# A change to a kernel

A Trainium2 kernel in raw Bass. Each change is traced through the code before it is run; then its result is given, and at the end why.

## The inputs

From the reference program:

~~~python
kernel_name = 'mk_gnn_preln_d2_gnn_r8_703ef8'
~~~

The reference program's inputs, by name, type and shape:

~~~text
x: float32 [6250, 256]
src: int32 [106250]
dst: int32 [106250]
edge_weight: float32 [106250]
L0_gnn_ln6_g: float32 [256]
L0_gnn_ln6_b: float32 [256]
L0_gnn_W6: float32 [256, 256]
L0_gnn_b6: float32 [256]
L0_gnn_ln7_g: float32 [256]
L0_gnn_ln7_b: float32 [256]
L0_gnn_W7: float32 [256, 256]
L0_gnn_b7: float32 [256]
L0_gnn_Wp: float32 [256, 256]
L0_gnn_bp: float32 [256]
L1_gnn_gat_W: float32 [256, 256]
L1_gnn_att_src: float32 [4, 64]
L1_gnn_att_dst: float32 [4, 64]
L1_gnn_gat_bias: float32 [256]
L1_gnn_prelu1_a: float32 [256]
L1_gnn_Wq: float32 [256, 256]
L1_gnn_bq: float32 [256]
L1_gnn_Wk: float32 [256, 256]
L1_gnn_bk: float32 [256]
L1_gnn_Wv: float32 [256, 256]
L1_gnn_bv: float32 [256]
L1_gnn_Wskip: float32 [256, 256]
L1_gnn_bskip: float32 [256]
L1_gnn_prelu2_a: float32 [256]
~~~

## The kernel

This version passes the check below. Parts that the changes do not touch are left out, as marked.

~~~python
from contextlib import ExitStack
import concourse.bass as bass
from concourse import mybir
F32 = mybir.dt.float32
I32 = mybir.dt.int32
I16 = mybir.dt.int16
ALU = mybir.AluOpType
ACT = mybir.ActivationFunctionType
P = 128
N = 6250
E = 106250
D = 256
# ... lines 13 to 18 left out
NT = -(-N // P)
NP = NT * P
NW = NP + P
ROW = 260
RW = D + 1
AGW = 264
AW = D + 3
SLOTS = P + 32
UW = 16
GW = UW * P
NGW = NC // UW
NBW = 4
# ... lines 31 to 48 left out
    def chain(self, ins):
        self.k += 1
        ins.then_inc(self.sem, 1)
        self.eng.wait_ge(self.sem, self.base + self.k)
        return ins
# ... lines 54 to 76 left out
def first_layer(nc, m, a):
    TB = 4
    NTB = NGW // TB
    B = 16
    A = SLOTS // B
    LB = 7
    NLB = NT // LB
    CW = D + 1
    LD, ST, KN = 16, 32, 10
    NH = NBW * UW
# ... lines 87 to 89 left out
    with ExitStack() as c:
        tag = "g1_"
        sb = lambda n, s, d=F32: c.enter_context(nc.sbuf_tensor(tag + n, s, d))
        sem = semaphores(nc, c, tag)
        psb = lambda n: c.enter_context(nc.psum_tensor(tag + n, [P, 512], F32))
# ... lines 95 to 100 left out
        a_, o1r, o2, w6r = sb("a", [P, D]), sb("o1", [P, RW]), sb("o2", [P, D]), sb("w6r", [P, 2, D])
        nb, lt = w6r[:, 0, :], w6r[:, 1, :]
        crep = o2[:].rearrange("p (k n) -> p k n", k=2)
        o1, td, base6 = o1r[:, 0:D], sb("td", [P, 1]), sb("base6", [P, D])
        st1, mv1, sd1, rd = sb("st1", [P, 6]), sb("mv1", [P, 2]), sb("sd1", [P, 1]), sb("rd", [P, 1])
        gcol, ccol, c6w = sb("gcol", [P, 2]), sb("ccol", [P, 2]), sb("c6w", [P, D])
# ... lines 107 to 109 left out
        hsum, hsq, hvar = sb("hsum", [P, NT]), sb("hsq", [P, NT]), sb("hvar", [P, NT])
        facs, rinv = sb("facs", [P, NT, 3]), sb("rinv", [P, NT])
        sums = m.gq[0:TB * A, 0:NTB * TB * B].rearrange("p (t g b) -> p t g b", t=NTB, g=TB)
        part, al = sb("part", [NGW, SLOTS]), sb("al", [NGW, 2 * P])
        d0c, d0k, d0m, shm, blk, eb = (sb("d0c", [NGW, 1], I32), sb("d0k", [NGW, 3], I32), sb("d0m", [NGW, 3]), sb("shm", [NGW, 4]),
                                       sb("blk", [NGW, 1]), sb("eb", [NGW, NT + 1]))
        degT, deg, pos, dis = sb("degT", [NT, P]), sb("deg", [P, NT]), sb("pos", [P, NT]), sb("dis", [P, NT])
        srI, srF, shF, sr16 = sb("srI", [P, 2, NH], I32), sb("srF", [P, NH]), sb("shF", [P, NH]), sb("sr16", [NH, P], I16)
# ... lines 118 to 120 left out
        nww, baw, xbw = sb("nww", [1, NGW + 1]), sb("baw", [1, NGW + 1]), sb("xbw", [1, NGW + 1])
        relz, wxx = sb("relz", [P, UW]), sb("wxx", [P, UW])
        zrow = sb("zrow", [P, 2, AGW])
        dstR, loF, hiF = m.lastE[:].bitcast(I32), sb("loF", [P, NC]), sb("hiF", [P, NC])
        lo = m.mk[:, 0:2 * UW * TB * B].rearrange("p (r n) -> p r n", r=2)
        hi = m.mk[:, 2 * UW * TB * B:2 * UW * TB * (A + B)].rearrange("p (r n) -> p r n", r=2)
# ... lines 127 to 133 stand in the diff
        psX, ps, psT, psO = (psb(n) for n in ("psX", "ps", "psT", "psO"))
        psZ = psO[:, 0:2 * NGW].rearrange("p (j g) -> p j g", j=2)
        psD = psT[:, 128:128 + NGW]
        s_x = [sem(f"x{j}") for j in range(NLB)]
        s_t1 = [sem(f"t1{j}") for j in range(NLB)]
        s_g = [[sem(f"gath{b}{q}") for q in range(UW // QW)] for b in range(NBW)]
        s_sl = [sem(f"sl{b}") for b in range(NBW)]
        (s_set, s_var, s_sd, s_nm, s_nrm, s_sqr, s_fac, s_fsd, s_dl, s_ld, s_si, s_w, s_w6, s_sr, s_srt, s_sr16, s_srow, s_v, s_d0,
         s_rel, s_rel2, s_lo, s_hi, s_mm, s_sums, s_wst, s_part, s_ct, s_rr, s_tab, s_xo, s_xm, s_xq, s_accz, s_acc, s_ast, s_dg,
         s_al, s_mm2, s_sq, s_dis, s_col, s_lh, s_lk, s_lr, s_fill, s_fw, s_fp, s_z, s_z1, s_fin) = (sem(n) for n in (
             "set", "var", "sd", "nm", "nrm", "sqr", "fac", "fsd", "dl", "ld", "si", "w", "w6", "sr", "srt", "sr16", "srow", "v", "d0",
             "rel", "rel2", "lo", "hi", "mm", "sums", "wst", "part", "ct", "rr", "tab", "xo", "xm", "xq", "accz", "acc", "ast", "dg",
             "al", "mm2", "sq", "dis", "col", "lh", "lk", "lr", "fill", "fw", "fp", "z", "z1", "fin"))
# ... lines 147 to 150 left out
        rows = lambda t_: t_[0:NP, :].rearrange("(t p) n -> p t n", p=P)
        batch = lambda j: slice(j * LB, j * LB + LB)
        WLOADS = ((m.w7, "W7T"), (m.wp, "WpT"), (m.wv, "Wv"), (m.wsk, "Wskip"))
        NWL = len(WLOADS) + len(m.ROWS) + 1
        turned_of = lambda b: (oh[:].rearrange("p u e -> p (u e)"), m.mk[:, 0:UW * P])[b % 2]
        @block.gpsimd
        def _(pool):
            nc.gpsimd.memset(m.ones[:], 1.0)
            nc.gpsimd.memset(m.eps[:], LN_EPS)
            nc.gpsimd.memset(m.ident[:], 0.0).then_inc(s_set, 1)
# ... lines 161 to 168 left out
            nc.gpsimd.memset(zrow[:], 0.0).then_inc(s_set, 1)
# ... lines 170 to 175 left out
            for g in range(NGW):
# ... lines 177 to 180 left out
                if g == NBW:
                    pool.wait_ge(s_col, 16)
# ... lines 183 to 187 left out
            for u in range(EARLY2):
                pool.indirect_dma_start(m.gathered(D)[:, 0, u, :], None, m.t2, IOA(ap=m.srcI[:, u:u + 1], axis=0)).then_inc(m.ahead2[u // QW], 16)
        @block.sync
        def _(sp):
            with nc.allow_non_contiguous_dma(reason="first destination of each group"):
                sp.dma_start(d0w[0:1, 0:NGW], a["ends"][0:1, :, 0]).then_inc(s_dl, 16)
                sp.dma_start(d0c[:], a["ends"][0:1, :, 0].rearrange("a g -> g a")).then_inc(s_dl, 16)
            for j in range(1, NLB, 2):
                sp.dma_start(h[:, batch(j), 0:D], rows(a["x"])[:, batch(j), :]).then_inc(s_x[j], 16)
                if j == 1:
                    sp.dma_start(dstR, a["dst_cols"]).then_inc(s_ld, 16)
                    sp.dma_start(m.wF[:, 0:NC], a["w_cols"]).then_inc(s_ld, 16)
            sp.dma_start(m.srcI[:], a["src_cols"]).then_inc(s_si, 16)
            sp.wait_ge(s_set, 2)
            sp.dma_start(m.t1[NP:NW, :], zrow[:, 0, 0:AW]).then_inc(s_z1, 16)
            with nc.allow_non_contiguous_dma(reason="two vectors as columns"):
# ... lines 204 to 237 stand in the diff
                    sp.dma_start(m.wsum.rearrange("(t g a b) -> g a t b", g=TB, a=A, b=B)[gi],
# ... lines 239 to 256 stand in the diff
                sp.wait_ge(s_own, n * LD + LD)
                hold(m, sp)
            def store(n, start):
                sp.wait_ge(s_res, n + 1)
                sp.wait_ge(s_st, n * ST + ST)
                hold(m, sp)
                sp.dma_start(m.x1[bass.ds(start, P), :], o1r[:]).then_inc(s_st, 16)
                sp.dma_start(m.t2[bass.ds(start, P), :], o2[:]).then_inc(s_st, 16)
# ... lines 265 to 283 left out
            sp.dma_start(m.t2[bass.ds(last, P), :], o2[:]).then_inc(s_fin, 16)
            sp.dma_start(m.x1[bass.ds(last, P), :], o1r[:]).then_inc(s_st, 16)
# ... lines 286 to 288 left out
            sp.wait_ge(s_z, 16 * 9)
        @block.vector
        def _(dve):
# ... lines 292 to 310 left out
            def table():
# ... lines 312 to 314 left out
                y.chain(nc.vector.tensor_scalar(d0h[:], d0w[0:1, 0:NGW], 5, None, ALU.arith_shift_right))
                nc.vector.tensor_copy(d0f[:, 0, :], d0w[0:1, 0:NGW])
                nc.vector.tensor_scalar(d0f[:, 1, :], d0h[:], 2.0, None, ALU.mult).then_inc(s_d0, 1)
                y.chain(nc.vector.memset(zero[:], 0.0))
                y.chain(nc.vector.tensor_tensor(spw[0:1, 0:NGW], d0w[0:1, 1:NGW + 1], d0w[0:1, 0:NGW], ALU.subtract))
# ... lines 320 to 325 stand in the diff
                y.chain(nc.vector.tensor_scalar(nww[0:1, 0:NGW], exw[:], 1.0, None, ALU.add))
                y.chain(nc.vector.tensor_tensor_scan(inw[:], nww[0:1, 0:NGW], zero[0:1, 0:NGW], 0.0, ALU.add, ALU.add))
                y.chain(nc.vector.memset(baw[0:1, 0:1], 0.0))
                y.chain(nc.vector.tensor_copy(baw[0:1, 1:NGW + 1], inw[:]))
                y.chain(nc.vector.tensor_tensor_scan(inw[:], exw[:], zero[0:1, 0:NGW], 0.0, ALU.add, ALU.add))
# ... lines 331 to 337 left out
                y.chain(nc.vector.tensor_tensor(cw[:, 1:NGW + 1, 3], d0w[0:1, 1:NGW + 1], rew[0:1, 1:NGW + 1], ALU.subtract))
# ... lines 339 to 342 left out
                y.chain(nc.vector.memset(m.wF[:, NC:NC + UW], 0.0))
            def shifts():
                dve.wait_ge(s_set, 2)
                nc.vector.tensor_scalar(m.steps[:], m.iota[:, 0:NT], float(P), None, ALU.mult)
                y.chain(nc.vector.tensor_scalar(m.first[:], m.iota[:, 0:NT], 0.0, None, ALU.is_equal))
                y.chain(nc.vector.memset(d0c[0:1, :], 0))
                y.chain(nc.vector.tensor_scalar(d0k[:, 0:1], d0c[:], 7, None, ALU.arith_shift_right))
                y.chain(nc.vector.tensor_scalar(d0k[:, 1:2], d0c[:], P - 1, None, ALU.bitwise_and))
                y.chain(nc.vector.tensor_scalar(d0k[:, 2:3], d0c[:], 31, None, ALU.bitwise_and))
                y.chain(nc.vector.tensor_scalar(d0k[:, 1:2], d0k[:, 1:2], 5, None, ALU.arith_shift_right))
                y.chain(nc.vector.tensor_copy(d0m[:], d0k[:]))
                nc.vector.tensor_scalar(shm[:], m.iota[0:NGW, 0:4], d0m[:, 1:2], None, ALU.is_equal)
                y.chain(nc.vector.tensor_scalar(blk[:], d0m[:, 0:1], 1.0, None, ALU.add))
                y.chain(nc.vector.tensor_scalar(eb[:], m.iota[0:NGW, 0:NT + 1], blk[:, 0:1], None, ALU.is_equal))
                dve.wait_ge(s_rel2, 1)
                nc.vector.tensor_scalar(m.rcolW[:, 0:NGW], psD, m.iotap[:, 0:1], None, ALU.is_equal)
            grp = lambda t_: t_.rearrange("p (g u) -> p g u", u=UW)
            wide = lambda j: psZ[:, j].unsqueeze(2).broadcast_to([P, NGW, UW])
            def places():
# ... lines 362 to 365 left out
            def halves():
# ... lines 367 to 369 left out
            def high():
                y.chain(nc.vector.tensor_copy(hiF[:], dstR))
                y.chain(nc.vector.tensor_tensor(grp(hiF[:]), grp(hiF[:]), wide(1), ALU.subtract))
            def own_sources():
# ... lines 374 to 378 left out
            def extra_windows():
                dve.wait_ge(s_accz, 1)
                hold(m, dve)
                dve.sem_inc(s_tab, 1)
                total, = load_wide(nc, m, dve, NGW, ("xb",))
                hold(m, dve)
                with dve.If(total > 0):
                    with dve.Fori(0, NGW) as g:
                        d0, nwin, xb = load_wide(nc, m, dve, g, ("d0", "nwin", "xb"))
                        hold(m, dve)
                        with dve.If(nwin > 1):
                            with dve.Fori(1, nwin) as i:
                                e1 = xb + i
                                nc.vector.tensor_copy(wxx[:], m.wF[:, bass.ds(g * UW, UW)])
                                nc.vector.tensor_scalar(relz[:], m.relW[:, bass.ds(g * UW, UW)], m.steps[:, bass.ds(i, 1)], None,
                                                        ALU.subtract).then_inc(s_xo, 1)
                                dve.wait_ge(s_xo, e1 * 2 - 1)
                                hold(m, dve)
                                for u in range(UW):
                                    last = nc.vector.tensor_scalar(oh[:, u, :], m.iota[:], relz[:, u:u + 1], None, ALU.is_equal)
                                last.then_inc(s_xo, 1)
                                dve.wait_ge(s_xm, e1)
                                hold(m, dve)
                                to = acc[0:1, bass.ds(window_start(nc, d0, i), P)]
                                nc.vector.tensor_tensor(to, to, psX[0:1, 0:P], ALU.add).then_inc(s_xq, 1)
                                dve.wait_ge(s_xq, e1)
# ... lines 405 to 411 stand in the diff
            for j in range(1, NLB):
                stats(j)
                between[j - 1]()
# ... lines 415 to 425 stand in the diff
                if t >= 2:
                    dve.wait_ge(s_mm, t - 1)
                y.k += 1
                nc.vector.tensor_tensor(four(hi[:, t % 2], A), upto(A), each(hiF[:], A), ALU.is_equal).then_inc(s_v, 1)
# ... lines 430 to 442 stand in the diff
                dve.wait_ge(s_t1[j], 16)
            dve.wait_ge(s_sqr, 4)
            for b in range(NBW):
# ... lines 446 to 456 stand in the diff
            for k in range(4):
                last = nc.vector.scalar_tensor_tensor(al[:, k * 32:k * 32 + SLOTS], part[:], shm[:, k:k + 1],
                                                      al[:, k * 32:k * 32 + SLOTS], ALU.mult, ALU.add)
# ... lines 460 to 470 stand in the diff
            nc.vector.tensor_scalar(deg[:], deg[:], 1e-30, None, ALU.max).then_inc(s_sq, 1)
            dve.wait_ge(s_fsd, 1)
            y.chain(nc.vector.reciprocal(rinv[:], facs[:, :, 0]))
            dve.wait_ge(s_sq, 2)
            y.chain(nc.vector.reciprocal(dis[:], dis[:]))
            y.chain(nc.vector.tensor_tensor(facs[:, :, 2], dis[:], pos[:], ALU.mult))
            nc.vector.tensor_tensor(facs[:, :, 1], facs[:, :, 2], rinv[:], ALU.mult).then_inc(s_dis, 1)
            for b in range(NBW):
                for i in range(4):
# ... lines 480 to 483 left out
                    nc.vector.tensor_tensor(pick[:, b % 2, us], hot[:, b, us].unsqueeze(2).broadcast_to([P, UB, 2, NT]),
                                            psW[:, i, 0:UB * 2 * NT].rearrange("p (u t v) -> p u v t", v=2, t=NT),
# ... lines 486 to 497 left out
            dve.wait_ge(s_w, 16 * NWL)
            dve.sem_inc(s_fp, 1)
            z = Tally(dve, s_chain)
            def spread(k, w, t, b, q):
# ... lines 502 to 505 left out
                nc.vector.tensor_tensor(wx[:, us], m.wF[:, bass.ds(k * UW + q * QW, QW)], G[:, b, us, QC], ALU.mult).then_inc(s_wx, 1)
                dve.wait_ge(s_wx, w * 4 + q + 1)
                hold(m, dve)
                for u in range(q * QW, q * QW + QW):
                    nc.vector.tensor_scalar(oh[:, u, :], m.iota[:], relx[:, u:u + 1], wx[:, u:u + 1],
                                            ALU.is_equal, ALU.mult).then_inc(s_oh, 1)
# ... lines 512 to 558 left out
        def _(pe):
            pe.wait_ge(s_set, 2)
            pe.wait_ge(s_d0, 1)
            nc.tensor.matmul(psO[:, 0:2 * NGW], m.ones[0:1, :], d0f[:].rearrange("a j g -> a (j g)"), start=True, stop=True).then_inc(s_rel, 1)
            pe.wait_ge(s_d0, 2)
            nc.tensor.matmul(psD, m.ones[0:1, :], rewf[0:1, 0:NGW], start=True, stop=True).then_inc(s_rel2, 1)
# ... lines 565 to 568 left out
            with pe.If(total > 0):
                with pe.Fori(0, NGW) as g:
                    nwin, xb = load_wide(nc, m, pe, g, ("nwin", "xb"))
                    hold(m, pe)
                    with pe.If(nwin > 1):
                        with pe.Fori(1, nwin) as i:
# ... lines 575 to 577 left out
                            for u in range(UW):
                                last = nc.tensor.matmul(psX[0:1, 0:P], wxx[:, u:u + 1], oh[:, u, :],
# ... lines 580 to 582 left out
            for c_ in range(NCH):
                n_ = min(P, NC - c_ * P)
                to = psX[0:n_, c_ * P:c_ * P + P] if c_ < 4 else ps[0:n_, (c_ - 4) * P:(c_ - 3) * P]
                last = nc.tensor.transpose(to, m.relW[:, c_ * P:c_ * P + n_], m.ident[:])
            last.then_inc(s_ct, 1)
            pe.wait_ge(s_sr, 1)
            nc.tensor.transpose(psT[0:NH, 0:P], srF[:], m.ident[:]).then_inc(s_srt, 1)
            for t in range(NTB):
                pe.wait_ge(s_lo, t + 1)
                pe.wait_ge(s_hi, t + 1)
                to = psW[0:TB * A, t // 8, t % 8 * TB * B:(t % 8 + 1) * TB * B]
                for u in range(UW):
# ... lines 595 to 600 stand in the diff
                last = nc.tensor.matmul(psT[:, 0:D], m.ones[:], m.w6[:, k, :], start=(k == 0), stop=(k == 1))
            last.then_inc(s_fp, 1)
            pe.wait_ge(s_rr, 1)
# ... lines 604 to 614 stand in the diff
                pe.wait_ge(s_lh, b + 1)
                for i in range(4):
                    if b > 0:
                        pe.wait_ge(s_lr, b * 4 - 3 + i)
                    for u in range(i * UB, i * UB + UB):
                        last = nc.tensor.matmul(psW[:, i, u % UB * 2 * NT:(u % UB + 1) * 2 * NT], turned_of(b)[:, u * P:u * P + P],
                                                facs[:, :, 0:2], start=True, stop=True)
                    last.then_inc(s_lk, 1)
            def node_turn(n):
                pe.wait_ge(s_add, n + 1)
                hold(m, pe)
                nc.tensor.transpose(psT[:, 0:P], a_[:, 0:P], m.ident[:])
                nc.tensor.transpose(psT[:, P:2 * P], a_[:, P:2 * P], m.ident[:]).then_inc(s_turn, 1)
            def node_multiply(n):
                pe.wait_ge(s_lt, n + 1)
                hold(m, pe)
                nc.tensor.matmul(psO[:, 0:D], lt[:, 0:P], m.w6[:, 0, :], start=True, stop=False)
                nc.tensor.matmul(psO[:, 0:D], lt[:, P:2 * P], m.w6[:, 1, :], start=False, stop=True).then_inc(s_prod, 1)
# ... lines 633 to 660 left out
        def _(act):
            for j in range(0, NLB, 2):
                act.dma_start(h[:, batch(j), 0:D], rows(a["x"])[:, batch(j), :]).then_inc(s_x[j], 16)
# ... lines 664 to 674 left out
            def squares(j):
                act.wait_ge(s_nrm, j + 1)
                act.wait_ge(s_t1[j], 16)
                for t in range(j * LB, j * LB + LB):
                    last = nc.scalar.activation(h[:, t, 0:D], h[:, t, 0:D], ACT.Square, accum_out=hsq[:, t:t + 1])
                last.then_inc(s_sqr, 1)
            deviation(0)
            for j in range(NLB):
                act.wait_ge(s_nm, j + 1)
                normalise(j, range(0, LB - 2))
                if j + 1 < NLB:
                    deviation(j + 1)
                normalise(j, range(LB - 2, LB)).then_inc(s_nrm, 1)
            act.wait_ge(s_ct, 1)
            whole, over = NC // P, NC % P
            nc.scalar.activation(rr[:, 0:4, :].rearrange("p c e -> p (c e)"), psX[:], ACT.Copy)
            nc.scalar.activation(rr[:, 4:whole, :].rearrange("p c e -> p (c e)"), ps[:, 0:(whole - 4) * P], ACT.Copy)
            nc.scalar.activation(rr[0:over, whole, :], ps[0:over, (whole - 4) * P:(whole - 3) * P], ACT.Copy).then_inc(s_rr, 1)
            act.wait_ge(s_srt, 1)
# ... lines 694 to 699 stand in the diff
            nc.scalar.activation(dis[:], deg[:], ACT.Sqrt).then_inc(s_sq, 1)
            def node(n):
                act.wait_ge(s_turn, n + 1)
                hold(m, act)
                nc.scalar.activation(lt, psT[:, 0:D], ACT.Copy).then_inc(s_lt, 1)
                act.wait_ge(s_var1, n + 1)
# ... lines 706 to 709 left out
            with act.Fori(0, NGW) as k:
                nwin, past = load_pack(nc, m, act, k)
                base = past + k
                with act.Fori(0, nwin) as i:
# ... lines 714 to 717 left out
                    nc.scalar.activation(stage[:], ps[:, 0:CW], ACT.Copy).then_inc(s_ev, 1)
# ... lines 719 to 721 left out
def second_layer(nc, m, a_in):
    tag = "g2_"
    table, resid = m.t2, m.x1
    bias = m.row("b7")
    LD, ST, KN = 48, 32, 5
    with ExitStack() as c:
        sb = lambda n, s, d=F32: c.enter_context(nc.sbuf_tensor(tag + n, s, d))
        sem = semaphores(nc, c, tag)
        psb = lambda n: c.enter_context(nc.psum_tensor(tag + n, [P, 512], F32))
# ... lines 731 to 738 left out
        lt, t3 = sb("lt", [P, 3, D]), sb("t3", [P, AGW])
        st, mv, sd, rd = sb("st", [P, 6]), sb("mv", [P, 2]), sb("sd", [P, 1]), sb("rd", [P, 1])
        ps, psT, psO, psP, psG = (psb(n) for n in ("ps", "psT", "psO", "psP", "psG"))
# ... lines 742 to 752 left out
        s_ew, s_w, s_d0, s_rel, s_seg, s_pw, s_mst, s_mask, s_fin = (sem(n) for n in ("ew", "w", "d0", "rel", "seg", "pw", "mst", "mask", "fin"))
        WLOADS = ((gw, "gat_W"), (gwT, "gat_WT"), (att, "att"), (wqT, "WqT"), (wkb, "WkTb"))
        block = c.enter_context(nc.Block())
        @block.gpsimd
        def _(pool):
# ... lines 758 to 767 left out
            for u in range(EARLY3):
                pool.indirect_dma_start(m.gathered(AGW)[:, 0, u, :], None, m.t3, IOA(ap=m.srcI[:, u:u + 1], axis=0)).then_inc(m.ahead3, 16)
        @block.sync
        def _(sp):
            def load(n, start):
                sp.dma_start(own[:], table[bass.ds(start, P), 0:D]).then_inc(s_own, 16)
# ... lines 774 to 777 left out
            def store(n, start):
# ... lines 779 to 781 left out
                sp.dma_start(m.xa[bass.ds(start, P), :], o2[:]).then_inc(s_st, 16)
                sp.dma_start(m.t3[bass.ds(start, P), :], t3[:]).then_inc(s_st, 16)
# ... lines 784 to 792 left out
            for t_, n in WLOADS:
                sp.dma_start(t_[:], a_in[n].rearrange("(k p) n -> p k n", p=P)).then_inc(s_w, 16)
            with nc.allow_non_contiguous_dma(reason="a column of biases"):
                sp.dma_start(bqc[:], a_in["bq"].rearrange("(k p) -> p k", p=P)).then_inc(s_w, 16)
# ... lines 797 to 810 left out
            sp.dma_start(m.t3[bass.ds(last, P), :], t3[:]).then_inc(s_fin, 16)
            sp.dma_start(m.xa[bass.ds(last, P), :], o2[:]).then_inc(s_st, 16)
# ... lines 813 to 817 left out
        def _(dve):
# ... lines 819 to 856 left out
            def spread(k, w, q):
                dve.wait_ge(s_ohu, w * UW + (q + 1) * QW)
                hold(m, dve)
                for u in range(q * QW, q * QW + QW):
                    nc.vector.tensor_scalar(oh[:, u, :], m.iota[:], relx[:, u:u + 1], wx[:, u:u + 1],
                                            ALU.is_equal, ALU.mult).then_inc(s_oh, 1)
            def node(n, between):
# ... lines 864 to 882 left out
                nc.vector.tensor_scalar(nb[:], o2[:], mv[:, 0:1], 0.0, ALU.subtract, ALU.max).then_inc(s_nrm, 1)
# ... lines 884 to 887 left out
            with dve.Fori(0, NGW) as k:
                nwin, past = load_pack(nc, m, dve, k)
                base = past + k
                with dve.Fori(0, nwin) as i:
# ... lines 892 to 898 left out
                    def between():
# ... lines 900 to 908 left out
        def _(pe):
            def products():
                pe.wait_ge(s_d0, 1)
                nc.tensor.matmul(psG[:, 0:NGW], m.ones[0:1, :], d0f[:], start=True, stop=True).then_inc(s_rel, 1)
                pe.wait_ge(s_w, 16 * (len(WLOADS) + 1))
# ... lines 914 to 926 left out
            def turn(n, src, ready, done):
# ... lines 928 to 930 left out
                nc.tensor.transpose(psT[:, P:2 * P], src[:, P:2 * P], m.ident[:]).then_inc(done, 1)
# ... lines 932 to 949 left out
            between = {0: (0, 1), 4: (2,), 8: (3,), 12: (4,)}
# ... lines 951 to 981 left out
        def _(act):
            def evict(n, r, ready, done):
                act.wait_ge(ready, n + 1)
                hold(m, act)
                nc.scalar.activation(lt[:, r, :], psT[:, 0:D], ACT.Copy).then_inc(done, 1)
# ... lines 987 to 993 left out
            def result(n):
# ... lines 995 to 998 left out
                nc.scalar.activation(t3[:], psG[:, 0:AGW], ACT.Copy, scale=rd[:, 0:1]).then_inc(s_res, 1)
            act.wait_ge(s_zero, 1)
            act.sem_inc(s_ev, 1)
            with act.Fori(0, NGW) as k:
                nwin, past = load_pack(nc, m, act, k)
                base = past + k
                with act.Fori(0, nwin) as i:
# ... lines 1006 to 1009 left out
                    nc.scalar.activation(stage[:], ps[:, 0:D], ACT.Copy).then_inc(s_ev, 1)
# ... lines 1011 to 1015 left out
def gat_layer(nc, m):
# ... lines 1017 to 1020 left out
    with ExitStack() as c:
        sb = lambda n, s, d=F32: c.enter_context(nc.sbuf_tensor(tag + n, s, d))
        sem = semaphores(nc, c, tag)
        psb = lambda n, s: c.enter_context(nc.psum_tensor(tag + n, s, F32))
# ... lines 1025 to 1033 left out
        v, v2, t4, lt, q_ = sb("v", [P, D]), sb("v2", [P, D]), sb("t4r", [P, RW]), sb("lt", [P, 2, P]), sb("q", [P, RW])
        skip = sb("skip", [P, D])
        mx, ls, m2, ab, sm, rs = (sb(n, [P, H]) for n in ("mx", "ls", "m2", "ab", "sm", "rs"))
        psA, psP, ps, psN, psO, psR = (psb("psA", [P, 512]), psb("psP", [P, 512]), psb("ps", [P, 512]), psb("psN", [P, 512]),
                                       psb("psO", [P, 512]), psb("psR", [P, 512]))
        psW, psK = psb("psW", [P, 512]), psb("psK", [P, 512])
# ... lines 1040 to 1072 left out
        def _(pool):
# ... lines 1074 to 1086 left out
            for u in range(EARLY4):
                pool.indirect_dma_start(m.gathered(RW)[:, 0, u, :], None, m.t4, IOA(ap=m.srcI[:, u:u + 1], axis=0)).then_inc(m.ahead4[u // QW], 16)
        @block.sync
        def _(sp):
            def load(start):
                sp.dma_start(rec[:], m.t3[bass.ds(start, P), :]).then_inc(s_own, 16)
            def store_rows(n, start):
# ... lines 1094 to 1096 left out
                sp.dma_start(m.t4[bass.ds(start, P), :], t4[:]).then_inc(s_st4, 16)
            def store(n, start):
# ... lines 1099 to 1101 left out
                sp.dma_start(m.qk[bass.ds(start, P), :], q_[:]).then_inc(s_st, 16)
                sp.dma_start(m.sk[bass.ds(start, P), :], skip[:]).then_inc(s_st, 16)
# ... lines 1104 to 1109 left out
            def places(k, b):
                sp.dma_start(relb[:, b % 2, :], m.relrow[bass.ds(k * (UW * P), UW * P)].partition_broadcast(P)).then_inc(s_rb[b % 2], 16)
            def window(k, r):
                d0, = load_wide(nc, m, sp, k, ("d0",))
                sp.dma_start(win[:, r, :], m.t3[bass.ds(d0, P), ROW:AGW]).then_inc(s_win[r], 16)
            def row_masks(k, r):
                sp.dma_start(mkr[:, r, :], m.rmask[bass.ds(k * (3 * (P + 1)), 3 * (P + 1))].partition_broadcast(H)).then_inc(s_mk[r], 16)
            def body(k, kq, kh, b, past):
# ... lines 1118 to 1127 left out
                if logits:
                    d0, = load_wide(nc, m, sp, k, ("d0",))
                    nwin, xb = load_pack(nc, m, sp, k)
                    with sp.If(nwin > 1):
                        with sp.Fori(1, nwin) as i:
                            sp.wait_ge(s_xpa, xb + i)
                            hold(m, sp)
                            sp.dma_start(winx[:], m.t3[bass.ds(window_start(nc, d0, i), P), ROW:AGW]).then_inc(s_xwin, 16)
# ... lines 1136 to 1160 left out
            sp.dma_start(m.t4[bass.ds(last, P), :], t4[:]).then_inc(s_fin, 16)
# ... lines 1162 to 1166 left out
        def _(dve):
            y = Tally(dve, s_node)
            def one_hot(k, b, q):
# ... lines 1170 to 1173 left out
                nc.vector.tensor_tensor(oh[:, b % 2, us, :], m.iota[:].unsqueeze(1).broadcast_to([P, QW, P]),
                                        relx[:, us].unsqueeze(2).broadcast_to([P, QW, P]), ALU.is_equal).then_inc(s_oh, 1)
            def turned_hot(b, value, q):
                dve.wait_ge(s_rb[b % 2], value)
                hold(m, dve)
                nc.vector.tensor_scalar(ohT[:, q * QW:q * QW + QW, :].rearrange("p u e -> p (u e)"),
                                        relb[:, b % 2, q * QW * P:(q + 1) * QW * P], m.iotap[:, 0:1], None,
                                        ALU.is_equal).then_inc(s_hT, 1)
            def extra_turned(b, i, fill):
                nc.vector.tensor_scalar(ohT[:].rearrange("p u e -> p (u e)"), relb[:, b % 2, :], m.steps[:, bass.ds(i, 1)],
                                        m.iotap[:, 0:1], ALU.subtract, ALU.is_equal).then_inc(s_xoh, 1)
                dve.wait_ge(s_xoh, fill + 1)
                hold(m, dve)
            def extra_hot(k, i, fill, ch):
                nc.vector.tensor_scalar(relz[:], cols(m.relW, k), m.steps[:, bass.ds(i, 1)], None, ALU.subtract).then_inc(s_xch, 1)
# ... lines 1189 to 1195 left out
            def node_maxima(n):
# ... lines 1197 to 1200 left out
                sums, mine = hv(stage[:, 0:ROW]), hv(rec[:, 0:ROW])
                y.k += 1
                nc.vector.tensor_tensor(ls[:], mine[:, :, HC], rec[:, ROW:AGW], ALU.add).then_inc(s_node, 1)
# ... lines 1204 to 1209 left out
                nc.vector.tensor_tensor(e[:, 1], ls[:], m2[:], ALU.subtract).then_inc(s_ex, 1)
            def node_factors(n):
                y.at(n * KN + 5)
                sums = hv(stage[:, 0:ROW])
# ... lines 1214 to 1219 left out
            def node_rows(n):
                y.at(n * KN + 8)
                sums = hv(stage[:, 0:ROW])
# ... lines 1223 to 1232 left out
            def node_prelu(n):
                dve.wait_ge(s_st4, n * 16 + 16)
                hold(m, dve)
                nc.vector.scalar_tensor_tensor(t4[:, 0:D], v[:], 0.0, m.row("prelu1"), ALU.min, ALU.mult).then_inc(s_x1, 1)
                dve.wait_ge(s_x1, n * 2 + 1)
                hold(m, dve)
                nc.vector.scalar_tensor_tensor(t4[:, 0:D], v[:], 0.0, t4[:, 0:D], ALU.max, ALU.add).then_inc(s_x1, 1)
# ... lines 1240 to 1272 left out
            def body(k, kq, kh, b, past):
# ... lines 1274 to 1276 left out
                nwin1, xb1, n1 = 1, 0, 0
                if agg:
                    nwin1, xb1 = past or load_pack(nc, m, dve, k - 1)
                    n1 = xb1 + (k - 1)
# ... lines 1281 to 1311 left out
                if agg:
                    dve.wait_ge(s_pf, k)
                    dve.wait_ge(s_ev, n1 + 1)
# ... lines 1315 to 1339 left out
                if logits:
# ... lines 1341 to 1357 left out
                    nc.vector.tensor_tensor(z[:, :, UW], psB[:, 0], M[:, :, 0], ALU.subtract).then_inc(s_z, 1)
# ... lines 1359 to 1387 left out
        def _(pe):
# ... lines 1389 to 1407 left out
            def node_multiply(n):
# ... lines 1409 to 1415 left out
                nc.tensor.matmul(psK[:, 0:D], m.ones[0:1, :], m.bsk[:], start=False, stop=True).then_inc(s_prod, 1)
            def body(k, kq, kh, b, past):
# ... lines 1418 to 1420 left out
                nwin1, xb1, n1 = 1, 0, 0
                if agg:
                    nwin1, xb1 = past or load_pack(nc, m, pe, k - 1)
                    n1 = xb1 + (k - 1)
                def add(q):
                    if q == 0:
                        pe.wait_ge(s_ev, n1 + 1)
# ... lines 1428 to 1438 left out
                if agg:
                    pe.wait_ge(s_exp, k)
                    hold(m, pe)
                    nc.tensor.matmul(psF, m.ones[0:1, :], pf[:], start=True, stop=True).then_inc(s_pf, 1)
# ... lines 1443 to 1458 left out
                if logits:
# ... lines 1460 to 1462 left out
                    nc.tensor.transpose(psR[0:H, P:2 * P], W[:, :, UW - 1], m.ident[:]).then_inc(s_rt, 1)
# ... lines 1464 to 1466 left out
                if logits:
# ... lines 1468 to 1470 left out
                    nc.tensor.transpose(psB[:, 1], Out[:], m.ident[0:H, 0:H]).then_inc(s_bt, 1)
# ... lines 1472 to 1479 left out
                if agg:
                    with pe.If(nwin1 > 1):
                        with pe.Fori(1, nwin1) as i:
                            pe.wait_ge(s_ev, n1 + i + 1)
# ... lines 1484 to 1498 left out
        def _(act):
# ... lines 1500 to 1528 left out
            def body(k, kq, kh, b, past):
                logits, agg, lead = parts(k)
                nwin1, xb1, n1 = 1, 0, 0
                if agg:
                    nwin1, xb1 = past or load_pack(nc, m, act, k - 1)
                    n1 = xb1 + (k - 1)
# ... lines 1535 to 1593 left out
def transformer_layer(nc, m):
# ... lines 1595 to 1597 left out
    with ExitStack() as c:
        sb = lambda n, s, d=F32: c.enter_context(nc.sbuf_tensor(tag + n, s, d))
        sem = semaphores(nc, c, tag)
        psb = lambda n, s: c.enter_context(nc.psum_tensor(tag + n, s, F32))
# ... lines 1602 to 1611 left out
        skip, xa, an, lt, base_ = sb("skip", [P, D]), sb("xa", [P, D]), sb("an", [P, RW]), sb("lt", [P, 2, P]), sb("base", [P, D])
        v, o, rs = sb("v", [P, D]), sb("o", [P, D]), sb("rs", [P, 1])
        psA, ps, psN, psO, psR = (psb("psA", [P, 2, 512]), psb("ps", [P, 2, 512]), psb("psN", [P, 512]),
                                   psb("psO", [P, 512]), psb("psR", [P, 512]))
# ... lines 1616 to 1659 left out
        def _(sp):
# ... lines 1661 to 1676 left out
            def places(k, b):
# ... lines 1678 to 2111 left out
def build(nc, a, out):
    with ExitStack() as c:
        sb = lambda n, s, d=F32: c.enter_context(nc.sbuf_tensor(n, s, d))
        m = Shared()
        m.ROWS = ("b6", "g7", "c7", "b7", "bp", "gat_bias", "prelu1", "prelu2", "bv")
        m.ident, m.ones, m.iota = sb("ident", [P, P]), sb("ones", [P, P]), sb("iota", [P, P])
        m.iotap, m.eps = sb("iotap", [P, 1]), sb("eps", [P, 1])
        m.srcI, m.relW = sb("srcI", [P, NC], I32), sb("relW", [P, NC + UW])
        m.mk = sb("mk", [P, 2 * NGW * 2 * UW])
# ... lines 2121 to 2127 left out
        m.bsk = sb("bsk", [1, D])
        m.rows = sb("rows", [P, len(m.ROWS), D])
# ... lines 2130 to 2132 left out
        m.xa, m.t2, m.sk = (dram(n, (NW, D)) for n in ("xa", "t2", "sk"))
        m.t1, m.x1 = dram("t1", (NW, AW)), dram("x1", (NW, RW))
        m.wsum, m.degd = dram("wsum", (NGW * SLOTS,)), dram("degd", (NP,))
        m.t3, m.t4, m.qk = dram("t3", (NW, AGW)), dram("t4", (NW, RW)), dram("qk", (NW, RW))
        m.rmask = dram("rmask", (NGW * 3 * (P + 1),))
        m.srow = nc.dram_tensor("srow", (NBW * UW * P,), I16, kind="Internal").ap()
# ... lines 2139 to 2146 left out
            m.w6, m.w7, m.wp = (sb(n, [P, 2, D]) for n in ("w6", "w7", "wp"))
# ... lines 2148 to 2167 left out
    after = per(dst[2:], UW - 1).copy()
# ... lines 2169 to 2190 left out
~~~

## The check

Each version is built for the chip and then run in the instruction-level simulator with its race detector on. The run must end, and the outputs must be finite and agree with the reference within bounds. A version can fail by a data race, a semaphore race, a deadlock, NaN or inf, wrong values, a read of memory that it has not written, or a refusal by the build. The simulator fills memory that was never written with NaN and refuses most reads of bytes that still belong to an earlier tile.

## Change 1, to the kernel above

~~~diff
--- before.py
+++ after.py
@@ -127,7 +127,7 @@
         rr = sb("rr", [P, NCH, P], I16)
         with ExitStack() as rows_only:
             h = rows_only.enter_context(nc.sbuf_tensor(tag + "h", [P, NT, AW], F32))
-        srow = sb("srow", [P, 2, UW * P], I16)
+        srow = sb("srow", [P, NBW, UW * P], I16)
         hot = sb("hot", [P, NBW, UW, NT])
         pick = sb("pick", [P, 2, UW, 2, NT])
         psW = c.enter_context(nc.psum_tensor(tag + "psW", [P, 4, 512], F32))
@@ -204,34 +204,39 @@
                 for t_, n in ((gcol, "g6"), (ccol, "c6")):
                     sp.dma_start(t_[:], a[n].rearrange("(k p) -> p k", p=P)).then_inc(s_w6, 16)
             sp.dma_start(w6r[:], a["W6T"].rearrange("(k p) n -> p k n", p=P)).then_inc(s_w6, 16)
+            def weights(n0, n1):
+                for k, n in list(enumerate(m.ROWS))[n0:n1]:
+                    sp.dma_start(m.rows[:, k, :], a[n].partition_broadcast(P)).then_inc(s_w, 16)
+            def matrices():
+                for t_, n in WLOADS:
+                    sp.dma_start(t_[:], a[n].rearrange("(k p) n -> p k n", p=P)).then_inc(s_w, 16)
+                sp.dma_start(m.bsk[:], a["bskip"].rearrange("(a n) -> a n", a=1)).then_inc(s_w, 16)
+            def zero_rows(tables):
+                for t_, n in tables:
+                    sp.dma_start(t_[NP - P:NW, :].rearrange("(k p) n -> p k n", p=P), zrow[:, :, 0:n]).then_inc(s_z, 16)
+            meanwhile = (lambda: weights(0, 5), lambda: weights(5, len(m.ROWS)), matrices,
+                         lambda: zero_rows(((m.t2, D), (m.x1, RW), (m.t3, AGW), (m.xa, D))),
+                         lambda: zero_rows(((m.sk, D), (m.t4, RW), (m.qk, RW))))
             def rows_store(j):
                 sp.wait_ge(s_nrm, j + 1)
                 sp.dma_start(rows(m.t1)[:, batch(j), :], h[:, batch(j), :]).then_inc(s_t1[j], 16)
             for j in range(NLB):
+                if j < len(meanwhile):
+                    meanwhile[j]()
                 rows_store(j)
                 if j == 4:
                     sp.wait_ge(s_acc, 1)
                     sp.dma_start(m.degd.rearrange("(a n) -> a n", a=1), acc[0:1, 0:NP]).then_inc(s_ast, 16)
-                    sp.wait_ge(s_sr16, 1)
-                    sp.dma_start(m.srow.rearrange("(q e) -> q e", e=P), sr16[:]).then_inc(s_srow, 16)
+            sp.wait_ge(s_sr16, 1)
+            sp.dma_start(m.srow.rearrange("(q e) -> q e", e=P), sr16[:]).then_inc(s_srow, 16)
             sp.wait_ge(s_ast, 16)
             sp.dma_start(degT[:], m.degd.rearrange("(t n) -> t n", n=P)).then_inc(s_dg, 16)
-            for k, n in enumerate(m.ROWS):
-                sp.dma_start(m.rows[:, k, :], a[n].partition_broadcast(P)).then_inc(s_w, 16)
-            for t_, n in WLOADS:
-                sp.dma_start(t_[:], a[n].rearrange("(k p) n -> p k n", p=P)).then_inc(s_w, 16)
-            sp.dma_start(m.bsk[:], a["bskip"].rearrange("(a n) -> a n", a=1)).then_inc(s_w, 16)
-            def sources(b):
-                sp.dma_start(srow[:, b % 2, :], m.srow[b * UW * P:(b + 1) * UW * P].partition_broadcast(P)).then_inc(s_sl[b], 16)
             sp.wait_ge(s_srow, 16)
-            for j in range(2):
+            for j in range(4):
                 sp.wait_ge(s_t1[j], 16)
-            sp.wait_ge(s_sqr, 2)
-            sources(0)
-            sources(1)
-            for t_, n in ((m.t2, D), (m.x1, RW)):
-                sp.dma_start(t_[NP - P:NW, :].rearrange("(k p) n -> p k n", p=P), zrow[:, :, 0:n]).then_inc(s_z, 16)
-            sp.wait_ge(s_z, 16 * 2)
+            sp.wait_ge(s_sqr, 4)
+            for b in range(NBW):
+                sp.dma_start(srow[:, b, :], m.srow[b * UW * P:(b + 1) * UW * P].partition_broadcast(P)).then_inc(s_sl[b], 16)
             sp.wait_ge(s_sums, 2)
             with nc.allow_non_contiguous_dma(reason="the blocks of a group's own rows and columns"):
                 for gi in range(TB):
@@ -239,18 +244,14 @@
                                  sums[gi * A:gi * A + A, :, gi, :]).then_inc(s_wst, 16)
             sp.wait_ge(s_wst, 16 * TB)
             sp.dma_start(part[:], m.wsum.rearrange("(g n) -> g n", n=SLOTS)).then_inc(s_part, 16)
+            sp.wait_ge(s_dis, 1)
+            with nc.allow_non_contiguous_dma(reason="three columns of the table"):
+                sp.dma_start(rows(m.t1)[:, :, D:AW], facs[:]).then_inc(s_col, 16)
             sp.wait_ge(s_rr, 1)
             places = m.relrow.rearrange("(c w e) -> w c e", w=P, e=P)
             sp.dma_start(places[:, 0:NC // P, :], rr[:, 0:NC // P, :]).then_inc(s_z, 16)
             sp.dma_start(places[0:NC % P, NC // P, :], rr[0:NC % P, NC // P, :]).then_inc(s_z, 16)
-            sp.wait_ge(s_dis, 1)
-            with nc.allow_non_contiguous_dma(reason="three columns of the table"):
-                sp.dma_start(rows(m.t1)[:, :, D:AW], facs[:]).then_inc(s_col, 16)
-            for b in range(2, NBW):
-                sp.wait_ge(s_lh, b - 1)
-                sources(b)
-            for t_, n in ((m.t3, AGW), (m.xa, D), (m.sk, D), (m.t4, RW), (m.qk, RW)):
-                sp.dma_start(t_[NP - P:NW, :].rearrange("(k p) n -> p k n", p=P), zrow[:, :, 0:n]).then_inc(s_z, 16)
+            sp.wait_ge(s_z, 16 * 7)
             sp.wait_ge(s_col, 16)
             def load(n, start):
                 sp.dma_start(own[:], m.t1[bass.ds(start, P), :]).then_inc(s_own, 16)
@@ -320,6 +321,7 @@
                 y.chain(nc.vector.tensor_scalar(rew[0:1, 1:NGW + 1], spw[0:1, 0:NGW], P - 1, None, ALU.bitwise_and))
                 y.chain(nc.vector.memset(rew[0:1, 0:1], -1))
                 nc.vector.tensor_copy(rewf[:], rew[:]).then_inc(s_d0, 1)
+            def more_table():
                 y.chain(nc.vector.tensor_scalar(spw[0:1, 0:NGW], spw[0:1, 0:NGW], 7, None, ALU.arith_shift_right))
                 y.chain(nc.vector.tensor_copy(exw[:], spw[0:1, 0:NGW]))
                 y.chain(nc.vector.memset(nww[:], 1.0))
@@ -405,7 +407,10 @@
                                 hold(m, dve)
                 dve.sem_inc(s_acc, 1)
             lo_int = hiF[:].bitcast(I32)
-            between = (places, halves, high, shifts, extra_windows, own_sources)
+            def rest():
+                shifts()
+                extra_windows()
+            between = (places, halves, high, more_table, rest, own_sources)
             table()
             stats(0)
             factors(0)
@@ -415,11 +420,6 @@
                 factors(j)
             dve.wait_ge(s_set, 2)
             four = lambda t_, n: t_.rearrange("p (u g n) -> p u g n", u=UW, g=TB)
-            def sums_out(half):
-                n0, n1 = ((0, 8), (8, NTB))[half]
-                dve.wait_ge(s_mm, n1)
-                nc.vector.tensor_copy(sums[:, n0:n1].rearrange("p t g b -> p (t g b)"),
-                                      psW[0:TB * A, half, 0:(n1 - n0) * TB * B]).then_inc(s_sums, 1)
             for t in range(NTB):
                 each = lambda t_, n: t_[:, t * TB * UW:(t + 1) * TB * UW].rearrange("p (g u) -> p u g", u=UW).unsqueeze(3).broadcast_to([P, UW, TB, n])
                 upto = lambda n: m.iota[:, 0:n].unsqueeze(1).unsqueeze(1).broadcast_to([P, UW, TB, n])
@@ -430,13 +430,12 @@
                 nc.vector.tensor_tensor(four(lo[:, t % 2], B), upto(B), each(loF[:], B), ALU.is_equal).then_inc(s_lo, 1)
                 dve.wait_ge(s_v, y.base + y.k)
                 nc.vector.tensor_tensor(four(hi[:, t % 2], A), four(hi[:, t % 2], A), each(m.wF[:, 0:NC], A), ALU.mult).then_inc(s_hi, 1)
-            sums_out(0)
-            sums_out(1)
             def turned_sources(b):
                 dve.wait_ge(s_sl[b], 16)
                 if b >= 2:
                     dve.wait_ge(s_lk, (b - 1) * 4)
-                nc.vector.tensor_scalar(turned_of(b), srow[:, b % 2, :], m.iotap[:, 0:1], None, ALU.is_equal).then_inc(s_lh, 1)
+                nc.vector.tensor_scalar(turned_of(b), srow[:, b, :], m.iotap[:, 0:1], None, ALU.is_equal).then_inc(s_lh, 1)
+            dve.wait_ge(s_mm, NTB)
             turned_sources(0)
             turned_sources(1)
             for j in range(NLB):
@@ -446,11 +445,11 @@
                 last = nc.vector.tensor_tensor(hot[:, b], m.iota[:, 0:NT].unsqueeze(1).broadcast_to([P, UW, NT]),
                                                shF[:, b * UW:b * UW + UW].unsqueeze(2).broadcast_to([P, UW, NT]), ALU.is_equal)
             y.chain(last)
-            dve.wait_ge(s_w6, 16 * 3)
-            for k in range(2):
-                nc.vector.tensor_scalar(m.w6[:, k, :], w6r[:, k, :], gcol[:, k:k + 1], None, ALU.mult)
-                last = nc.vector.tensor_scalar(crep[:, k, :], m.ones[:], ccol[:, k:k + 1], None, ALU.mult)
-            last.then_inc(s_fw, 1)
+            dve.wait_ge(s_sqr, NLB)
+            nc.vector.tensor_scalar(hsq[:], hsq[:], 1.0 / D, None, ALU.mult)
+            y.chain(nc.vector.tensor_scalar(hsum[:], hsum[:], 1.0 / D, None, ALU.mult))
+            y.chain(nc.vector.tensor_tensor(hsum[:], hsum[:], hsum[:], ALU.mult))
+            nc.vector.tensor_tensor(hvar[:], hsq[:], hsum[:], ALU.subtract).then_inc(s_fac, 1)
             dve.wait_ge(s_part, 16)
             y.chain(nc.vector.scalar_tensor_tensor(part[:, P:SLOTS], m.iota[0:NGW, 0:SLOTS - P], d0m[:, 2:3], part[:, P:SLOTS],
                                                    ALU.is_lt, ALU.mult))
@@ -460,11 +459,11 @@
                 if k < 3:
                     y.chain(last)
             last.then_inc(s_al, 1)
-            dve.wait_ge(s_sqr, NLB)
-            nc.vector.tensor_scalar(hsq[:], hsq[:], 1.0 / D, None, ALU.mult)
-            y.chain(nc.vector.tensor_scalar(hsum[:], hsum[:], 1.0 / D, None, ALU.mult))
-            y.chain(nc.vector.tensor_tensor(hsum[:], hsum[:], hsum[:], ALU.mult))
-            nc.vector.tensor_tensor(hvar[:], hsq[:], hsum[:], ALU.subtract).then_inc(s_fac, 1)
+            dve.wait_ge(s_w6, 16 * 3)
+            for k in range(2):
+                nc.vector.tensor_scalar(m.w6[:, k, :], w6r[:, k, :], gcol[:, k:k + 1], None, ALU.mult)
+                last = nc.vector.tensor_scalar(crep[:, k, :], m.ones[:], ccol[:, k:k + 1], None, ALU.mult)
+            last.then_inc(s_fw, 1)
             dve.wait_ge(s_mm2, 1)
             y.chain(nc.vector.tensor_scalar(deg[:], psO[:, 0:NT], 1.0, None, ALU.add))
             y.chain(nc.vector.tensor_scalar(pos[:], deg[:], 0.0, None, ALU.is_gt))
@@ -595,6 +594,14 @@
                     last = nc.tensor.matmul(to, hi[:, t % 2, u * TB * A:(u + 1) * TB * A],
                                             lo[:, t % 2, u * TB * B:(u + 1) * TB * B], start=(u == 0), stop=(u == UW - 1))
                 last.then_inc(s_mm, 1)
+            pe.wait_ge(s_rr, 1)
+            for j in range(5):
+                nc.tensor.matmul(psX[:], m.ident[:], m.wF[:, 0:512], start=True, stop=True)
+            pe.wait_ge(s_dg, 16)
+            pe.wait_ge(s_al, 1)
+            nc.tensor.matmul(psO[:, 0:NT], degT[:], m.ident[0:NT, 0:NT], start=True, stop=False)
+            nc.tensor.matmul(psO[:, 0:NT], al[:, 0:P], eb[:, 1:NT + 1], start=False, stop=False)
+            nc.tensor.matmul(psO[:, 0:NT], al[:, P:2 * P], eb[:, 0:NT], start=False, stop=True).then_inc(s_mm2, 1)
             pe.wait_ge(s_fw, 1)
             pe.wait_ge(s_sr16, 1)
             for k in range(2):
@@ -604,11 +611,6 @@
             for k in range(2):
                 last = nc.tensor.matmul(psX[:, 0:D], crep[:, k, :], w6r[:, k, :], start=(k == 0), stop=(k == 1))
             last.then_inc(s_fp, 1)
-            pe.wait_ge(s_dg, 16)
-            pe.wait_ge(s_al, 1)
-            nc.tensor.matmul(psO[:, 0:NT], degT[:], m.ident[0:NT, 0:NT], start=True, stop=False)
-            nc.tensor.matmul(psO[:, 0:NT], al[:, 0:P], eb[:, 1:NT + 1], start=False, stop=False)
-            nc.tensor.matmul(psO[:, 0:NT], al[:, P:2 * P], eb[:, 0:NT], start=False, stop=True).then_inc(s_mm2, 1)
             pe.wait_ge(s_dis, 1)
             pe.wait_ge(s_sums, 2)
             for b in range(NBW):
@@ -694,6 +696,10 @@
             nc.scalar.activation(sr16[:], psT[0:NH, 0:P], ACT.Copy).then_inc(s_sr16, 1)
             for j in range(NLB):
                 squares(j)
+            for half, (n0, n1) in enumerate(((0, 8), (8, NTB))):
+                act.wait_ge(s_mm, n1)
+                nc.scalar.activation(sums[:, n0:n1].rearrange("p t g b -> p (t g b)"),
+                                     psW[0:TB * A, half, 0:(n1 - n0) * TB * B], ACT.Copy).then_inc(s_sums, 1)
             act.wait_ge(s_fac, 1)
             nc.scalar.activation(facs[:, :, 0], hvar[:], ACT.Sqrt, bias=m.eps[:, 0:1]).then_inc(s_fsd, 1)
             act.wait_ge(s_sq, 1)
~~~

### Trace

1. The diff, in its order:
- `srow` goes from 2 to `NBW`=4 slots of I16, laid over the freed `h`.
- SP: weight loads and seven `zero_rows` DMAs (`s_w`, `s_z`) move between the row stores. The `srow` DRAM store leaves the `j == 4` branch. All four `sources` loads are issued together after `s_t1[0..3]` and `s_sqr` 4. The `s_z` 32 wait goes.
- SP: the `facs` column store comes before the two `places` stores, then a new `wait_ge(s_z, 16 * 7)`.
- DVE: `table` is split; `shifts` and `extra_windows` join in `rest`; `sums_out` goes; `wait_ge(s_mm, NTB)` is added; the variance block and the `w6` scaling trade places.
- PE: `s_rr` wait, five matmuls into `psX`, and the degree matmuls in `psO` move earlier.
- ACT: copies `psW` into `sums` and increments `s_sums`.

2. Constants. N=6250 gives NT=49 and NP=6272; LB=7 gives NLB=7; NW=6400. `sums` and the slices fit NGW=52, NTB=13, NC=832, SLOTS=160, A=10. `NC` itself stands in a left-out line, but 106250/128 rounded up to groups of 64 columns gives 832.

3. Does the larger `srow` meet live parts of `h`? `h` takes 49*259*4 = 50764 bytes, a batch 7252. `srow` takes 4*2048*2 = 16384, `hot` 4*16*49*4 = 12544, `pick` 12544; together 41472, so `h` remains the larger. If laid from the start of `h`, `srow` covers batches 0, 1 and part of 2; `hot` ends at 28928, inside batch 3 (29008). SP waits for `s_t1[0..3]` and `s_sqr` 4: stores 0 to 3 have read, and squares 0 to 3 have written. DVE waits for every `s_t1[j]` and `s_sqr` 4 before `hot`. `pick` reaches batch 5, and `dve.wait_ge(s_sqr, NLB)` stands before it. Those waits cover the overlay.

4. Does the new SP order hang? At `j == 4`, `s_acc` comes from `extra_windows`, now in `between[4]`, run after `stats(5)`. Its needs are x loads and earlier work, not stores 5 or 6. `s_sr16` comes from ACT after `s_ct` and `s_srt`; the latter needs `s_sr` from `between[5]`. That is reachable while SP performs stores 5 and 6. SP then waits for `s_sqr` 4, which ACT gives from stores already issued. No loop here.

5. The `table` split: does a consumer run before its producer? `more_table` is `between[3]` and `rest` is `between[4]`. Inside `rest`, `shifts` writes `m.steps` before `extra_windows` reads it, with chained waits between. `extra_windows` issues `sem_inc(s_tab, 1)` only after both, so `load_wide` users follow the whole table. `rewf` and `s_d0` 2 still come in `table`, feeding `s_rel2`. The bodies of `places` and `halves` are left out; of what comes from `table`, their printed neighbour `high` uses only `psZ`.

6. ACT now evacuates `sums`. After squares 0..6 it waits for `s_mm` 8, reads bank 0 (8*64 = 512 columns), then waits for 13 and reads bank 1 (320 columns). While it reads bank 0, PE can be writing only bank 1 for t=8..12. The Trainium skill's PSUM page makes a collision a matter of one bank and quadrant, and these banks differ. PE's later `psW` matmuls wait for `s_sums` 2. DVE's overwrite of `m.mk[:, 0:2048]`, the `lo` area, is guarded by `dve.wait_ge(s_mm, NTB)`, replacing the removed wait. `srow[:, b, :]` has four distinct slots, so no reuse wait is needed.

7. Rotations between DVE, ACT and PE. DVE signals `s_fac` before waiting for `s_part`; `s_part` needs `s_wst`, which needs `s_sums` 2, which needs all squares and `s_mm` 13. ACT gives it before waiting for `s_fac`. PE waits for `s_dg` and `s_al`, then signals `s_mm2`; DVE gives `s_al` first, then `s_fw`, then waits for `s_mm2`. PE takes `s_fw` after `s_mm2`. No cycle. `turned_sources(2)` waits for `s_lk` 4, from the first two trips' loop as before.

8. Five `psX` matmuls: fp32, 128x128 by 128x512, one full bank. `wait_ge(s_rr, 1)` puts ACT's reads of `psX` before them. `m.wF[:, 0:512]` was loaded before DVE multiplied by it for `s_hi`, which PE has waited for. The last `psX` result is overwritten in `psX[:, 0:D]` by `crep` with start=True. The `psO` degree group overwrites `psZ`; its last DVE reader is `high`, ahead of `s_al`. Harmless.

9. Weight loads: `s_w` still totals 4+9+1 = 14 DMAs, equal to `NWL`. The destinations `m.rows` and `m.w7` are tensors of their own; the allocation of `wv` and `wsk` is left out.

10. Which increments can meet `sp.wait_ge(s_z, 16 * 7)`? At j=3, four DMAs add to `s_z` (t2, x1, t3, xa). At j=4, three more (sk, t4, qk). That is seven, worth 112. But before the wait SP also issues `places[:, 0:NC // P, :]` and `places[0:NC % P, ...]`, each with `.then_inc(s_z, 16)`. Nine are issued, worth 144, and the wait asks for 112.

11. Does an earlier wait establish that the seven had landed before the `places` stores were issued? Between them SP waits for `s_nrm`, `s_acc`, `s_sr16`, `s_ast`, `s_srow`, `s_t1`, `s_sqr`, `s_sums`, `s_wst`, `s_dis`, `s_rr`. None is `s_z` and none counts a zero-row DMA. The older code waited for 32 when only two DMAs had been issued, and its final 144 counts all nine. By the count alone, 112 may be made of 32 from `places` and 80 from the zero rows.

12. Can queue order save it? The Trainium skill's DMA page states that completion is not FIFO per issuing engine, and warns that two DMAs in flight on one semaphore can fill each other's count. The zero rows were issued long before and are likely done. The stores to `m.t2` and `m.x1` of the last window reach rows from 6144 up, which `zero_rows` also writes; the final `s_z` 144 wait comes later. If nothing else orders them, the same gap leaves a DRAM write against write unordered.

13. Weighing. Space, aliasing, PSUM handovers and the wait graph hold. The one doubt is the partial count on `s_z`: seven of nine equal increments, with no wait that counts the first seven ahead of the last two. It is structural and does not need unlucky timing for a detector, and it is met at the wait, before the later stores that would race. The forecast is a semaphore race, with the t2/x1 data race behind it.

Verdict before the run: it fails with a semaphore race (chance of passing: 14 in 100).

### Result

The version passed the check. It also gave the right result on a Trainium2 chip.

## Why change 1 passed

A near version failed with a data race:

~~~text
RaceCondition: Single-core race (core 0)
WRITE(mk) without proper synchronization with prior op READ(mk) which is PE instruction #187, but this WRITE is only synchronized with PE instructions through #186.
Prior Instruction I-4574 :  PE Matmult wait:S[g1_hi]>=12 out=[dt.float32@g1_psW_set+704:[[2048, 40], [1, 64]]] in=[dt.float32@mk_set+1024:[[3328, 128], [1, 64]], dt.float32@mk_set+2688:[[3328, 128], [1, 40]]] start_tensor_calc=True stop_tensor_calc=False tile_size=(128, 64) tile_position=(0, 0) 
[cut]
~~~

From that version to this one:

~~~diff
--- before.py
+++ after.py
@@ -436,4 +436,5 @@
                     dve.wait_ge(s_lk, (b - 1) * 4)
                 nc.vector.tensor_scalar(turned_of(b), srow[:, b, :], m.iotap[:, 0:1], None, ALU.is_equal).then_inc(s_lh, 1)
+            dve.wait_ge(s_mm, NTB)
             turned_sources(0)
             turned_sources(1)
~~~

The easiest break is in `m.mk`. `lo` is `m.mk[:, 0:2048]`, and `hi` fills columns 2048 to 3328. `turned_sources(1)` writes `m.mk[:, 0:UW * P]`, which is all of `lo`.

Before the change, `sums_out(1)` stood ahead of that write with `dve.wait_ge(s_mm, n1)`, n1 = 13. Its copy is now on ACT, so ACT's wait orders nothing on DVE. The added `dve.wait_ge(s_mm, NTB)` restores the order.

The near version lacks only that line. Its last DVE wait on `s_mm` is `dve.wait_ge(s_mm, t - 1)`, which is 11 at t = 12 and covers trips 0 to 10. The message names a matmul with output at psW+704 = 512 + 3*64, a wait on `g1_hi` of 12 and reads at mk+1024 and mk+2688. That is t = 11, u = 0, the first matmul not covered, as "only synchronized with PE instructions through #186" says. The write is likely that of `turned_sources(1)`.

The deciding rule comes from the code and the message: a write over an operand must be ordered after its last reader, here by the writer's own wait.

The trace in hindsight. Step 6 found the deciding line. Step 13 went wrong: from `sp.wait_ge(s_z, 16 * 7)` after nine issued DMAs it forecast a semaphore race and called it "structural", assuming without a test that nothing separates the first seven from the last two. Step 10, which describes the count, holds; steps 11 and 12 pass over SP's wait for `s_srow` 16, on a store issued from the same queue after the seven zero-row DMAs and waited for before the `places` stores.

The arithmetic is right: 4 + 3 + 2 DMAs make 144 against 112. The code shows all nine issued from SP on one queue, the two `places` stores last. That issue order alone does not order their writes; no message says what orders the last two increments for the checker. The order on the chip rests on SP's wait for `s_srow` 16, whose store was issued on the same queue after the zero rows. The passing version still has this count, and the one chip run showed no harm. An ill-timed run is not run.

Step 7 is also loose: `turned_sources(2)` waits for `s_lk` 4, the four increments of trip 0 alone, not of two trips.

To carry over. When a copy moves to another engine, list every later write on the old engine that relied on the wait beside that copy, and check that the old engine still waits for the last reader. Report a partial count over same-queue DMAs, where the uncounted increments are ordered neither after the wait nor after the counted ones.
